# A change to a kernel

A Trainium2 kernel in raw Bass. Each change is traced through the code before it is run; then its result is given, and at the end why.

## The inputs

From the reference program:

~~~python
kernel_name = 'mk_conv_seq_d1_conv_nchw256_r4_8aa79f'
~~~

The reference program's inputs, by name, type and shape:

~~~text
x: float32 [16, 64, 16, 16]
L0_conv_norm1_g: float32 [64]
L0_conv_norm1_b: float32 [64]
L0_conv_in_w: float32 [192, 64]
L0_conv_in_b: float32 [192]
L0_conv_out_w: float32 [64, 64]
L0_conv_out_b: float32 [64]
L0_conv_proj_w: float32 [64, 64]
L0_conv_proj_b: float32 [64]
L0_conv_norm2_g: float32 [64]
L0_conv_norm2_b: float32 [64]
L0_conv_fc1_w: float32 [256, 64]
L0_conv_fc1_b: float32 [256]
L0_conv_fc2_w: float32 [64, 256]
L0_conv_fc2_b: float32 [64]
~~~

## The kernel

This version passes the check below. Parts that the changes do not touch are left out, as marked.

~~~python
from contextlib import ExitStack
import numpy as np
import concourse.bass as bass
from concourse import mybir
F32 = mybir.dt.float32
F32R = mybir.dt.float32r
ALU = mybir.AluOpType
ACT = mybir.ActivationFunctionType
AX = mybir.AxisListType
B, C, HH, WW = 16, 64, 16, 16
WIN, SHIFT = 8, 4
HEADS = 8
D = C // HEADS
HIDDEN = 4 * C
EPS = 1e-6
P = 128
TOK = HH * WW
TILES = B // 2
L = WIN * WIN
BLK = TOK // P
GRP = BLK * 2
SLOTS = 4
RG = SLOTS * D
M2 = HIDDEN // P
STEP = 2 * TOK
STEPS = TILES // 2
ALL = TILES * TOK
QB = 4
VB = 5
AHEAD = 3
# ... lines 31 to 34 left out
E_SPREAD = E_SEL + 8
E_ONES = E_SPREAD + 16
E_SLOT = E_ONES + 2
E_ROW = E_SLOT + SLOTS
# ... lines 39 to 42 left out
def swin_block_kernel(nc, x_tok_d, x_ch_d, early_d, ident_d, late_d, out_d):
    ctx = ExitStack()
    with ctx:
        def sb(name, shape, dtype=F32):
            return ctx.enter_context(nc.sbuf_tensor(name, shape, dtype))
        def bank(name, n=1):
            return ctx.enter_context(nc.psum_tensor(name, [P, n, 512], F32))
        def sem(name):
            return ctx.enter_context(nc.semaphore(name))
# ... lines 52 to 59 left out
        spread16 = early[:, E_SPREAD:E_SPREAD + 16]
        ones2 = early[:, E_ONES:E_ONES + 2]
        slot_mask = early[:, E_SLOT:E_SLOT + SLOTS]
# ... lines 63 to 72 left out
        w_scaled = sb("w_scaled", [P, 3 * C])
        w_qkv = sb("w_qkv", [P, 3 * C])
# ... lines 75 to 82 left out
        zeros = sb("zeros", [P, P])
# ... lines 84 to 88 left out
        xhat = sb("xhat", [P, 2, TOK])
        xn = sb("xn", [P, 2, TOK])
        qk = sb("qk", [P, QB, 2, TOK])
        masked = sb("masked", [P, QB, SLOTS, 2, TOK])
        vz = sb("vz", [P, VB, 2, BLK, HEADS, 4 * D])
        row_max = sb("row_max", [P, 32])
        max_t = sb("max_t", [P, 32])
        max_x = sb("max_x", [P, 2, 512], F32R)
# ... lines 97 to 100 left out
        attn = sb("attn", [P, TOK])
        y_all = sb("y_all", [P, ALL])
        y_sq = sb("y_sq", [P, TOK])
        y_msq = sb("y_msq", [P, BLK, 2])
        y_var = sb("y_var", [P, BLK, 2])
        rstd2 = sb("rstd2", [P, BLK, 2])
        z_all = sb("z_all", [P, ALL])
        hidden = sb("hidden", [P, 2, M2, 2, STEP])
        result = sb("result", [P, 2, STEP])
# ... lines 110 to 117 stand in the diff
        late_loaded = sem("late_loaded")
        xch_loaded = sem("xch_loaded")
        zeros_set = sem("zeros_set")
        half_set = sem("half_set")
        mean_w_set = sem("mean_w_set")
# ... lines 123 to 128 stand in the diff
        w_in_scaled = sem("w_in_scaled")
        w_in_mean_done = sem("w_in_mean_done")
        w_qkv_made = sem("w_qkv_made")
        minus_sel_made = sem("minus_sel_made")
        late_products_done = sem("late_products_done")
        late_weights_made = sem("late_weights_made")
# ... lines 135 to 140 left out
        x_rstd_done = sem("x_rstd_done")
        x_scaled = sem("x_scaled")
        x_transposed = sem("x_transposed")
        xn_copied = sem("xn_copied")
        qk_projected = sem("qk_projected")
        v_projected = sem("v_projected")
        qk_first_copied = sem("qk_first_copied")
# ... lines 148 to 154 stand in the diff
        max_found = sem("max_found")
        max_transposed = sem("max_transposed")
        max_spread = sem("max_spread")
        scores_shifted = sem("scores_shifted")
        probs_done = sem("probs_done")
        values_weighed = sem("values_weighed")
# ... lines 161 to 172 left out
        z_done = sem("z_done")
# ... lines 174 to 178 left out
        stored = [sem(f"stored{s}") for s in range(STEPS)]
        XTOK = [(0, 1), (1, 2), (2, 4), (4, 8)]
        def xtok_load(k):
            return next(i for i, (a, b) in enumerate(XTOK) if a <= k < b)
        def tile_ok(k):
# ... lines 184 to 191 stand in the diff
            return ps_m[:, 1, :] if k < TILES - 2 else ps_u[:, 0, :]
# ... lines 193 to 212 stand in the diff
                sp.dma_start(out_d[:, s * STEP:(s + 1) * STEP], result[:, s % 2]).then_inc(stored[s], 16)
            for s in range(STEPS):
# ... lines 215 to 236 stand in the diff
                pe.wait_ge(xn_copied, k + 1)
                if k >= AHEAD + 3:
                    pe.wait_ge(z_done, k - AHEAD - 2)
# ... lines 240 to 246 stand in the diff
                if k == 0:
                    pe.wait_ge(qk_copied, 1)
                for n in range(BLK):
                    for w in range(2):
# ... lines 251 to 257 stand in the diff
            def project_qkv(k):
                project_qk(k)
                project_v(k)
            def score_unit(ps, base, stationary, k, w, n, g, u):
                b = k % QB
                r = base + RG * g
                t = slice((2 * n + u) * L, (2 * n + u + 1) * L)
                return nc.tensor.matmul(ps[L * u:L * u + L, g, n * TOK:(n + 1) * TOK], qk[r:r + RG, b, w, t],
                                        masked[r:r + RG, b, :, w, t], start=(n == 0), stop=True,
                                        skip_group_check=True, tile_position=(r, L * u))
# ... lines 268 to 276 stand in the diff
                if w == 0:
                    pe.wait_ge(q_masked[k % QB], 64 * (k // QB) + 64)
                if k + w == 0:
                    pe.wait_ge(max_found, 2)
                if k + w >= 1:
                    pe.wait_ge(probs_done, 2 * k + w)
            def scores(k, w):
                scores_ready(k, w)
                for n in range(BLK):
                    for g in range(2):
                        for u in range(2):
                            ins = score_unit(score_bank(k, w), 0, qk, k, w, n, g, u)
                ins.then_inc(scores_done, 1)
            def scores_both(k, w, j, v):
                scores_ready(k, w)
                scores_t_ready(j, v)
                for n in range(BLK):
                    for g in range(2):
                        for u in range(2):
                            ins = score_unit(ps_s, 0, qk, k, w, n, g, u)
                    if n == BLK - 1:
                        ins.then_inc(scores_done, 1)
                    for g in range(2):
                        for u in range(2):
                            score_unit(ps_t, C, qk, j, v, n, g, u)
            def scores_t(j, w):
                scores_t_ready(j, w)
                for n in range(BLK):
                    for g in range(2):
                        for u in range(2):
                            score_unit(ps_t, C, qk, j, w, n, g, u)
            def shift_scores(k, w):
                if w == 0:
                    pe.wait_ge(max_spread, k + 1)
                if k + w == 0:
                    pe.wait_ge(minus_sel_made, 1)
                for g in range(2):
                    ins = nc.tensor.matmul(ps_t[:, g, :], minus_sel[:, 2 * w + g].rearrange("q u j -> q (u j)"),
                                           max_x[:, k % 2, :], start=False, stop=True, skip_group_check=True)
                ins.then_inc(scores_shifted, 1)
            def weigh_values(k, w):
                pe.wait_ge(probs_done, 2 * k + w + 1)
                if w == 0:
# ... lines 320 to 327 stand in the diff
                        for h in range(SLOTS):
                            c = ((g * BLK + n) * SLOTS + h) * L
                            ins = nc.tensor.matmul(u5[32 * h:32 * h + 32, w, n, :, g, :],
                                                   vz[:, k % VB, w, n, SLOTS * g + h, :], probs[:, w, c:c + L],
                                                   start=True, stop=True, tile_position=(0, 32 * h))
                ins.then_inc(values_weighed, 1)
            def project_out(k):
                pe.wait_ge(attn_done, k + 1)
                if k == 0:
                    pe.wait_ge(late_weights_made, 6)
                    pe.wait_ge(w_fc1_made, 1)
                if k >= 1:
                    pe.wait_ge(y_var_done, k)
                o4 = ps_o[:, 0, 0:TOK].rearrange("q (n u i) -> q n u i", n=BLK, u=2)
                for u in range(2):
                    for j in range(4):
                        w, c = j // 2, 32 * (j % 2)
                        ins = nc.tensor.matmul(o4[32 * j:32 * j + 32, :, u, :], w_out[:, u, c:c + 32],
                                               attn[:, w * P:(w + 1) * P], start=True, stop=True, tile_position=(0, 32 * j))
                ins.then_inc(out_projected, 1)
            def y_sum(k):
                pe.wait_ge(y_done, k + 1)
                pe.wait_ge(y_squared, k + 1)
                for n in range(BLK):
                    for s in range(2):
                        for j in range(4):
                            c = n * P + 32 * j
                            src = y_sq[:, c:c + 32] if s else y_all[:, k * TOK + c:k * TOK + c + 32]
                            ins = nc.tensor.matmul(ps_o[32 * j:32 * j + 32, 0, 4 * n + 2 * s:4 * n + 2 * s + 2], src, ones2,
                                                   start=True, stop=True, tile_position=(0, 32 * j))
                ins.then_inc(y_summed, 1)
            def y_spread(k):
                pe.wait_ge(y_rstd_done, k + 1)
                if k < TILES - 2:
                    pe.wait_ge(v_copied, 2 * min(k + AHEAD + 3, TILES))
                elif k == TILES - 2:
                    pe.wait_ge(sums_transposed, TILES)
                else:
                    pe.wait_ge(z_done, k)
                for n in range(BLK):
                    for j in range(4):
                        ins = nc.tensor.matmul(spread_bank(k)[32 * j:32 * j + 32, n * P:(n + 1) * P],
                                               rstd2[:, n, j // 2:j // 2 + 1].to_broadcast([P, 32]), ident,
# ... lines 371 to 377 stand in the diff
                    pe.wait_ge(gelu_done, 2 * (s - 1) + m + 1)
                for w in range(2):
                    r = slice(C * w, C * w + C)
                    ins = nc.tensor.matmul(ps_h[m][:, w, :], w_fc1[r, m * P:(m + 1) * P],
                                           z_all[r, s * STEP:(s + 1) * STEP],
                                           start=True, stop=True, tile_position=(C * w, 0))
                ins.then_inc(fc1_done, 1)
            def fc2(s):
# ... lines 386 to 388 left out
                for m in range(M2):
                    for w in range(2):
                        ins = nc.tensor.matmul(ps_t[C * w:C * w + C, s % 2, :], w_fc2_t[:, m * C:(m + 1) * C],
                                               hidden[:, s % 2, m, w, :], start=(m == 0), stop=(m == M2 - 1),
                                               tile_position=(0, C * w))
# ... lines 394 to 400 stand in the diff
                                     start=True, stop=True)
                for m in range(M2):
                    nc.tensor.matmul(ps_o[:, 0, C + 1 + m:C + 2 + m], w_fc1_t[0:C, m * P:(m + 1) * P],
                                     vec[0:C, B2:B2 + 1], start=True, stop=True)
                nc.tensor.matmul(ps_o[:, 0, C + 3:C + 4], w_v_x, vec[0:C, B1:B1 + 1],
                                 start=True, stop=True).then_inc(late_products_done, 1)
            def fc1_mean():
                pe.wait_ge(w_fc1_scaled, 1)
                nc.tensor.matmul(ps_o[:, 0, TOK:2 * TOK], mean_w[:], w_fc1_s[0:C, :],
                                 start=True, stop=True).then_inc(w_fc1_mean_done, 1)
            def bias_of_v():
                pe.wait_ge(late_weights_made, 5)
                for w in range(2):
                    ins = nc.tensor.matmul(ps_o[C * w:C * w + C, 0, C + 4:C + 5], w_out[:, 0, :], b_v[:],
                                           start=True, stop=True)
                ins.then_inc(late_products_done, 1)
            def first_slot():
# ... lines 418 to 450 stand in the diff
                    x_transpose(t + AHEAD + 1)
                weigh_values(t, 0)
                project_out(t - 1)
                if t >= 2:
                    y_spread(t - 2)
            pe.wait_ge(zeros_set, 1)
            warm_up(8)
# ... lines 458 to 494 stand in the diff
            fc1(3, 1)
            fc2(3)
        @block.vector
        def _(dve):
            def groups(ap):
                return ap.rearrange("q (n c) -> q n c", n=GRP)
            def ln1_stats(k):
                b = k % 2
                dve.wait_ge(xtok_loaded[xtok_load(k)], 16)
                if k >= 2:
                    dve.wait_ge(x_var_done, k - 1)
                for n in range(GRP):
                    c = k * TOK + n * C
                    nc.vector.bn_stats(stats1[:, b, n, :], x_tok[:, c:c + C]).then_inc(x_stats_done, 1)
                dve.wait_ge(x_stats_done, GRP * k + GRP)
                for n in range(GRP):
                    ins = nc.vector.bn_aggr(mv1[:, b, n, :], stats1[:, b, n, :])
                ins.then_inc(x_moments_done, 1)
            def find_max(k, w):
                dve.wait_ge(scores_done, 2 * k + w + 1)
                if k >= 1:
                    dve.wait_ge(max_transposed, k)
# ... lines 517 to 519 left out
            def transpose_max(k):
                dve.wait_ge(max_found, 2 * k + 2)
                if k >= 1:
                    dve.wait_ge(max_spread, k)
                nc.vector.transpose(max_t[:], row_max[:]).then_inc(max_transposed, 1)
            def normalise(k):
# ... lines 526 to 528 left out
                nc.vector.transpose(sums[:].rearrange("q n r -> q (n r)"), ps_u[:, 0, :]).then_inc(sums_transposed, 1)
                dve.wait_ge(sums_transposed, k + 1)
                nc.vector.reciprocal(recip[:], sums[:, :, 2 * D:2 * D + 2]).then_inc(recip_done, 1)
# ... lines 532 to 534 left out
                nc.vector.tensor_tensor(attn_tok[:].rearrange("q n (u d) -> q n u d", u=2),
                                        sums[:, :, 0:2 * D].rearrange("q n (u d) -> q n u d", u=2),
                                        recip[:].unsqueeze(3).to_broadcast([P, 16, 2, D]),
                                        op=ALU.mult).then_inc(attn_scaled, 1)
# ... lines 539 to 542 left out
            def residual(k):
# ... lines 544 to 547 left out
                nc.vector.scalar_tensor_tensor(y_all[:, tokens(k)], ps_o[:, 0, 0:TOK], b_out[:, 0:1], x_ch[:, tokens(k)],
                                               op0=ALU.add, op1=ALU.add).then_inc(y_done, 1)
            def ln2_var(k):
# ... lines 551 to 554 left out
                o = ps_o[:, 0, 0:8].rearrange("q (n s w) -> q n s w", n=BLK, s=2)
                nc.vector.scalar_tensor_tensor(y_var[:], o[:, :, 1, :], EPS, y_msq[:],
                                               op0=ALU.add, op1=ALU.subtract).then_inc(y_var_done, 1)
            def ln2_scale(k):
                dve.wait_ge(y_rstd_spread, k + 1)
                nc.vector.tensor_tensor(z_all[:, tokens(k)], y_all[:, tokens(k)], spread_bank(k)[:, 0:TOK],
                                        op=ALU.mult).then_inc(z_done, 1)
            def mask_k_first(w):
                if w == 0:
                    dve.wait_ge(qk_first_copied, 1)
                else:
                    dve.wait_ge(qk_copied, 1)
                for h in range(3):
                    ins = nc.vector.tensor_scalar(masked[0:C, 0, h, w], qk[C:P, 0, w], slot_mask[C:P, h:h + 1], None,
                                                  op0=ALU.mult)
                ins.then_inc(k_masked_dve, 1)
            def late_weights():
                dve.wait_ge(late_products_done, 1)
                for u in range(2):
                    nc.vector.tensor_scalar(w_out[:, u, :], ps_o[:, 0, 0:C], row_mask[:, u:u + 1], None,
                                            op0=ALU.mult).then_inc(late_weights_made, 1)
                nc.vector.tensor_tensor(b_fc1[:], ps_o[:, 0, C + 1:C + 1 + M2], vec[:, FC1B:FC1B + M2],
                                        op=ALU.add).then_inc(late_weights_made, 1)
                nc.vector.tensor_tensor(b_out[:], ps_o[:, 0, C:C + 1], vec[:, PROJB:PROJB + 1],
                                        op=ALU.add).then_inc(late_weights_made, 1)
                nc.vector.tensor_tensor(b_v[:], ps_o[:, 0, C + 3:C + 4], vec[:, BV:BV + 1],
                                        op=ALU.add).then_inc(late_weights_made, 1)
                nc.vector.tensor_scalar(w_fc1_s[:], w_fc1_t, g2, None, op0=ALU.mult).then_inc(w_fc1_scaled, 1)
            def late_bias():
                dve.wait_ge(late_weights_made, 5)
                dve.wait_ge(late_products_done, 2)
                nc.vector.tensor_tensor(b_out[:], b_out[:], ps_o[:, 0, C + 4:C + 5], op=ALU.add).then_inc(late_weights_made, 1)
                dve.wait_ge(w_fc1_mean_done, 1)
# ... lines 588 to 599 stand in the diff
                if s >= 2:
                    dve.wait_ge(stored[s - 2], 16)
                nc.vector.scalar_tensor_tensor(result[:, s % 2, :], ps_t[:, s % 2, :], vec[:, FC2B:FC2B + 1],
                                               y_all[:, s * STEP:(s + 1) * STEP],
                                               op0=ALU.add, op1=ALU.add).then_inc(result_done, 1)
# ... lines 605 to 611 stand in the diff
                if tile_ok(t - 2):
                    ln2_var(t - 2)
                if tile_ok(t + 1):
# ... lines 615 to 651 stand in the diff
            ln2_var(TILES - 2)
            normalise(TILES - 1)
            ln2_scale(TILES - 2)
            residual(TILES - 1)
            ln2_var(TILES - 1)
            finish(0)
            ln2_scale(TILES - 1)
            finish(1)
            finish(2)
            finish(3)
        @block.scalar
        def _(act):
# ... lines 664 to 679 stand in the diff
                act.wait_ge(b_qk_made, 1)
                for w in range(2):
# ... lines 682 to 699 stand in the diff
                if k >= 1:
                    act.wait_ge(values_weighed, 2 * (k - 1) + w + 1)
                nc.scalar.activation(probs[:, w, :], ps_t[:].rearrange("q g c -> q (g c)"), ACT.Exp).then_inc(probs_done, 1)
            def square_y(k):
                act.wait_ge(y_done, k + 1)
# ... lines 705 to 716 stand in the diff
                    act.wait_ge(y_var_done, k)
                nc.scalar.activation(y_msq[:], ps_o[:, 0, 0:8].rearrange("q (n s w) -> q n s w", n=BLK, s=2)[:, :, 0, :],
                                     ACT.Square).then_inc(y_msq_done, 1)
            def gelu(s, m):
                act.wait_ge(fc1_done, 2 * s + m + 1)
# ... lines 722 to 727 left out
            def slot(t):
                exponentiate(t, 0)
                if tile_ok(t + AHEAD):
                    copy_qk(t + AHEAD)
                    copy_v(t + AHEAD)
                if tile_ok(t - 2):
                    square_mean(t - 2)
                exponentiate(t, 1)
                if tile_ok(t + AHEAD + 1):
                    copy_xn(t + AHEAD + 1)
                if tile_ok(t - 1):
# ... lines 739 to 741 left out
            for i, (a, b) in enumerate(XTOK[2:], 2):
                act.dma_start(x_tok[:, a * TOK:b * TOK], x_tok_d[:, a * TOK:b * TOK]).then_inc(xtok_loaded[i], 16)
                if i == 2:
                    act.dma_start(late[:], late_d).then_inc(late_loaded, 16)
            act.dma_start(x_ch[:], x_ch_d).then_inc(xch_loaded, 16)
            act.wait_ge(early_loaded, 16)
# ... lines 748 to 763 stand in the diff
            copy_v(2)
            exponentiate(0, 1)
            copy_xn(3)
            copy_qk(3)
            copy_v(3)
            copy_xn(4)
            for t in range(1, TILES):
                slot(t)
            square_mean(TILES - 2)
            gelu(0, 0)
            square_y(TILES - 1)
            gelu(0, 1)
            square_mean(TILES - 1)
# ... lines 777 to 780 left out
        def _(pool):
            def groups(ap):
                return ap.rearrange("q (n c) -> q n c", n=GRP)
            def ln1_rstd(k):
                b = k % 2
                pool.wait_ge(x_moments_done, k + 1)
                nc.gpsimd.tensor_scalar(var1[:, b, :], mv1[:, b, :, 1], 1.0, EPS,
                                        op0=ALU.mult, op1=ALU.add).then_inc(x_var_done, 1)
                pool.wait_ge(x_var_done, k + 1)
                nc.gpsimd.tensor_tensor(rstd1[:, b, :], var1[:, b, :], minus_half[:], op=ALU.pow).then_inc(x_rstd_done, 1)
            def ln1_scale(k):
                b = k % 2
                pool.wait_ge(x_rstd_done, k + 1)
                if k >= 2:
                    pool.wait_ge(x_transposed, k - 1)
                nc.gpsimd.tensor_tensor(groups(xhat[:, b, :]), groups(x_tok[:, tokens(k)]),
                                        rstd1[:, b, :].unsqueeze(2).to_broadcast([P, GRP, C]),
                                        op=ALU.mult).then_inc(x_scaled, 1)
            def spread_max(k):
                pool.wait_ge(max_transposed, k + 1)
                if k >= 2:
                    pool.wait_ge(scores_shifted, 2 * (k - 2) + 2)
                nc.gpsimd.tensor_tensor(max_x[:, k % 2, :].rearrange("q (n i) -> q n i", n=16),
                                        max_t[:].unsqueeze(1).to_broadcast([P, 16, 32]),
                                        spread16.unsqueeze(2).to_broadcast([P, 16, 32]),
                                        op=ALU.mult).then_inc(max_spread, 1)
            def ln2_rstd(k):
                pool.wait_ge(y_var_done, k + 1)
                if k >= 1:
                    pool.wait_ge(y_rstd_spread, k)
                nc.gpsimd.tensor_tensor(rstd2[:].rearrange("q n w -> q (n w)"), y_var[:].rearrange("q n w -> q (n w)"),
                                        minus_half[:], op=ALU.pow).then_inc(y_rstd_done, 1)
# ... lines 813 to 824 stand in the diff
            nc.gpsimd.memset(minus_half[:], -0.5).then_inc(half_set, 1)
            zero_masked(1)
# ... lines 827 to 837 stand in the diff
                slot(t)
            ln2_rstd(TILES - 2)
            ln2_rstd(TILES - 1)
def kernel(**inputs):
    import concourse.bacc as bacc
# ... lines 843 to 845 left out
    xr = np.roll(a["x"], (-SHIFT, -SHIFT), (2, 3)).reshape(2, TILES, C, HH // WIN, WIN, WW // WIN, WIN)
# ... lines 847 to 850 left out
    row_ch = (q // D // 2 % 2 * SLOTS + q // 32) * D + q % D
    qk_ch = (q % C // 32 * SLOTS + q % SLOTS) * D + q % 32 // SLOTS
    slot_mask = np.zeros((P, SLOTS), f)
    slot_mask[q, q % SLOTS] = 1
    in_w = np.concatenate([a["in_w"][qk_ch[:C]], a["in_w"][C + qk_ch[:C]], a["in_w"][2 * C:]], 0)
    sel8 = np.zeros((P, 4, 2), f)
    sel8[q, q % 32 // 8, q // L] = -1
    spread16 = np.zeros((P, 8, 2), f)
    spread16[q, q % 8, q // 32 % 2] = 1
    ones2 = np.zeros((P, 2), f)
    ones2[q, q // C] = 1.0 / C
    row_mask = np.zeros((P, 2), f)
    row_mask[q, q // D % 2] = 1
# ... lines 864 to 866 left out
    q_scale = np.where(q < C, float(D) ** -0.5, 1.0).astype(f)
# ... lines 868 to 870 left out
    early = np.concatenate([vecs, sel8.reshape(P, 8), spread16.reshape(P, 16), ones2, slot_mask, row_mask,
# ... lines 872 to 884 left out
    out = np.asarray(r.results[0]["out_d"]).reshape(2, C, TILES, HH // WIN, WW // WIN, WIN, WIN)
    out = out.transpose(0, 2, 1, 3, 5, 4, 6).reshape(B, C, HH, WW)
    return np.roll(out, (SHIFT, SHIFT), (2, 3))
~~~

## The check

Each version is built for the chip and then run in the instruction-level simulator with its race detector on. The run must end, and the outputs must be finite and agree with the reference within bounds. A version can fail by a data race, a semaphore race, a deadlock, NaN or inf, wrong values, a read of memory that it has not written, or a refusal by the build. The simulator fills memory that was never written with NaN and refuses most reads of bytes that still belong to an earlier tile.

## Change 1, to the kernel above

~~~diff
--- before.py
+++ after.py
@@ -110,8 +110,8 @@
         ps_s = bank("ps_s", 2)
         ps_t = bank("ps_t", 2)
         ps_m = bank("ps_m", 2)
-        ps_uo = bank("ps_uo", 2)
-        ps_u, ps_o = ps_uo[:, 0:1, :], ps_uo[:, 1:2, :]
+        ps_u = bank("ps_u")
+        ps_o = bank("ps_o")
         ps_h = [ps_s, ps_m]
         early_loaded = sem("early_loaded")
         ident_loaded = sem("ident_loaded")
@@ -123,6 +123,7 @@
         masked_zeroed = [sem(f"masked_zeroed{i}") for i in range(QB)]
         vz_zeroed = sem("vz_zeroed")
         vz_zeroed_act = sem("vz_zeroed_act")
+        vz_zeroed_dve = sem("vz_zeroed_dve")
         vz_set = sem("vz_set")
         bias_product_done = sem("bias_product_done")
         b_qk_made = sem("b_qk_made")
@@ -148,7 +149,7 @@
         qk_copied = sem("qk_copied")
         v_copied = sem("v_copied")
         k_masked_dve = sem("k_masked_dve")
-        k_masked_act = sem("k_masked_act")
+        k_masked_pool = sem("k_masked_pool")
         k_masked = [sem(f"k_masked{i}") for i in range(QB)]
         q_masked = [sem(f"q_masked{i}") for i in range(QB)]
         scores_done = sem("scores_done")
@@ -184,8 +185,6 @@
             return 0 <= k < TILES
         def tokens(k):
             return slice(k * TOK, (k + 1) * TOK)
-        def proj_bank(k):
-            return ps_uo if k == 1 else ps_m
         def score_bank(k, w):
             return ps_t if k == 0 and w == 1 else ps_s
         def spread_bank(k):
@@ -193,20 +192,20 @@
         block = ctx.enter_context(nc.Block())
         @block.sync
         def _(sp):
-            def mask_heads(k, dst, src, done):
+            def mask_heads(k, dst, src, done, heads=SLOTS):
                 b = k % QB
                 sp.wait_ge(qk_copied, k + 1)
                 if k < QB:
                     sp.wait_ge(masked_zeroed[k], 1)
                 else:
                     sp.wait_ge(scores_shifted, 2 * (k - QB) + 2)
-                for h in range(SLOTS):
+                for h in range(heads):
                     sp.dma_start(masked[dst + h:dst + C:SLOTS, b, h], qk[src + h:src + C:SLOTS, b]).then_inc(done, 16)
             for i, (a, b) in enumerate(XTOK[:2]):
                 sp.dma_start(x_tok[:, a * TOK:b * TOK], x_tok_d[:, a * TOK:b * TOK]).then_inc(xtok_loaded[i], 16)
             mask_heads(0, C, 0, q_masked[0])
             for k in range(1, TILES):
-                mask_heads(k, 0, C, k_masked[k % QB])
+                mask_heads(k, 0, C, k_masked[k % QB], 2 if k == 1 else SLOTS)
                 mask_heads(k, C, 0, q_masked[k % QB])
             for s in range(STEPS):
                 sp.wait_ge(result_done, s + 1)
@@ -215,22 +214,17 @@
                 sp.wait_ge(stored[s], 16)
         @block.tensor
         def _(pe):
-            def warm_up(products):
+            def warm_up(products, ps=ps_t):
                 for _ in range(products):
-                    nc.tensor.matmul(ps_t[:, 0, 0:P], zeros[:], zeros[:], start=True, stop=True)
+                    nc.tensor.matmul(ps[:, 0, 0:P], zeros[:], zeros[:], start=True, stop=True)
             def x_transpose(k):
                 pe.wait_ge(x_scaled, k + 1)
                 if k == 0:
                     pe.wait_ge(ident_loaded, 16)
-                if k == 1:
-                    pe.wait_ge(b_qk_made, 1)
-                    pe.wait_ge(w_qkv_made, 1)
-                if k == 2:
-                    pe.wait_ge(v_copied, 4)
-                if k >= 3:
+                if k >= 1:
                     pe.wait_ge(v_copied, 2 * k)
                 for n in range(BLK):
-                    ins = nc.tensor.transpose(proj_bank(k)[:, 0, n * P:(n + 1) * P],
+                    ins = nc.tensor.transpose(ps_m[:, 0, n * P:(n + 1) * P],
                                               xhat[:, k % 2, n * P:(n + 1) * P], ident)
                 ins.then_inc(x_transposed, 1)
             def project_qk(k):
@@ -240,7 +234,7 @@
                 for w in range(2):
                     r = slice(C * w, C * w + C)
                     for s in range(2):
-                        ins = nc.tensor.matmul(proj_bank(k)[C * s:C * s + C, w, 0:TOK], w_qkv[r, C * s:C * s + C],
+                        ins = nc.tensor.matmul(ps_m[C * s:C * s + C, w, 0:TOK], w_qkv[r, C * s:C * s + C],
                                                xn[r, k % 2, :], start=True, stop=True, tile_position=(C * w, C * s))
                 ins.then_inc(qk_projected, 1)
             def project_v(k):
@@ -251,7 +245,7 @@
                         r = slice(C * w, C * w + C)
                         for u in range(2):
                             t = slice((2 * n + u) * L, (2 * n + u + 1) * L)
-                            ins = nc.tensor.matmul(proj_bank(k)[C * u:C * u + C, w, TOK + n * C:TOK + (n + 1) * C],
+                            ins = nc.tensor.matmul(ps_m[C * u:C * u + C, w, TOK + n * C:TOK + (n + 1) * C],
                                                    xn[r, k % 2, t], w_qkv[r, 2 * C:3 * C],
                                                    start=True, stop=True, tile_position=(C * w, C * u))
                 ins.then_inc(v_projected, 1)
@@ -268,9 +262,12 @@
             def scores_ready(k, w):
                 if k == 0:
                     pe.wait_ge(k_masked_dve, w + 1)
-                    pe.wait_ge(k_masked_act, w + 1)
+                    pe.wait_ge(k_masked_pool, w + 1)
                 elif w == 0:
-                    pe.wait_ge(k_masked[k % QB], 64 * (k // QB) + (64 if k % QB else 0))
+                    pe.wait_ge(k_masked[k % QB], 64 * (k // QB) + (0, 32, 64, 64)[k % QB])
+                if k == 1 and w == 0:
+                    pe.wait_ge(k_masked_dve, 3)
+                    pe.wait_ge(k_masked_pool, 3)
                 if k >= 1:
                     pe.wait_ge(max_found, 2 * k + w)
             def scores_t_ready(k, w):
@@ -320,8 +317,8 @@
                     pe.wait_ge(v_copied, 2 * k + 2)
                     if k >= 1:
                         pe.wait_ge(sums_transposed, k)
-                    if k == 0:
-                        pe.wait_ge(vz_set, 2)
+                    if k in (0, VB - 1):
+                        pe.wait_ge(vz_set, 4 if k else 2)
                 u5 = ps_u[:, 0, :].rearrange("q (w n e g i) -> q w n e g i", w=2, n=BLK, e=2, g=2)
                 for g in range(2):
                     for n in range(BLK):
@@ -371,7 +368,7 @@
                                                start=True, stop=True, tile_position=(0, 32 * j))
                 ins.then_inc(y_rstd_spread, 1)
             def fc1(s, m):
-                pe.wait_ge(z_done, TILES - 2 if s == 0 and m == 1 else 2 * s + 2)
+                pe.wait_ge(z_done, 2 * s + 2)
                 if s == 0:
                     pe.wait_ge(w_fc1_made, 1)
                 if s >= 1:
@@ -394,7 +391,7 @@
                 ins.then_inc(fc2_done, 1)
             def late_products():
                 pe.wait_ge(late_loaded, 16)
-                pe.wait_ge(v_copied, 2)
+                pe.wait_ge(b_qk_made, 1)
                 nc.tensor.matmul(ps_o[:, 0, 0:C], out_w_x, proj_w_t, start=True, stop=True)
                 for w in range(2):
                     nc.tensor.matmul(ps_o[C * w:C * w + C, 0, C:C + 1], proj_w_t, vec[0:C, OUTB:OUTB + 1],
@@ -418,33 +415,34 @@
                 scores_t(0, 0)
                 x_transpose(2)
                 shift_scores(0, 0)
-                late_products()
                 project_qkv(2)
                 scores_both(1, 0, 0, 1)
                 shift_scores(0, 1)
                 x_transpose(3)
                 weigh_values(0, 0)
                 scores(1, 1)
+                project_qkv(3)
                 fc1_mean()
                 bias_of_v()
-                project_qkv(3)
-                x_transpose(4)
             def slot(t):
                 more = tile_ok(t + 1)
                 if more:
                     scores_both(t + 1, 0, t, 0)
                 else:
                     scores_t(t, 0)
+                if t == 1:
+                    x_transpose(AHEAD + 1)
                 shift_scores(t, 0)
+                if t == 1:
+                    weigh_values(0, 1)
                 if tile_ok(t + AHEAD):
                     project_qkv(t + AHEAD)
-                weigh_values(t - 1, 1)
                 if t >= 2:
+                    weigh_values(t - 1, 1)
                     y_sum(t - 2)
                 if more:
                     scores_both(t + 1, 1, t, 1)
                 else:
-                    fc1(0, 0)
                     scores_t(t, 1)
                 shift_scores(t, 1)
                 if tile_ok(t + AHEAD + 1):
@@ -458,37 +456,40 @@
             pe.wait_ge(early_loaded, 16)
             nc.tensor.matmul(ps_o[:, 0, 0:1], w_in_t[0:C, 0:2 * C], vec[0:C, B1:B1 + 1],
                              start=True, stop=True).then_inc(bias_product_done, 1)
-            warm_up(2)
+            warm_up(4)
             pe.wait_ge(mean_w_set, 1)
             pe.wait_ge(w_in_scaled, 1)
             nc.tensor.matmul(ps_u[:, 0, 0:3 * C], mean_w[:], w_scaled[0:C, :],
                              start=True, stop=True).then_inc(w_in_mean_done, 1)
-            warm_up(4)
+            warm_up(6)
             x_transpose(0)
-            warm_up(1)
+            warm_up(2)
             pe.wait_ge(w_qkv_made, 1)
             project_qk(0)
-            warm_up(4)
+            late_products()
+            project_v(0)
+            scores(0, 0)
             x_transpose(1)
-            scores(0, 0)
+            warm_up(2, ps_u)
+            scores(0, 1)
             project_qkv(1)
-            scores(0, 1)
-            project_v(0)
+            warm_up(6, ps_u)
             first_slot()
             for t in range(1, TILES):
                 slot(t)
             weigh_values(TILES - 1, 1)
             y_sum(TILES - 2)
+            fc1(0, 0)
+            y_spread(TILES - 2)
+            project_out(TILES - 1)
             fc1(0, 1)
             fc1(1, 0)
-            y_spread(TILES - 2)
-            project_out(TILES - 1)
+            y_sum(TILES - 1)
             fc2(0)
             fc1(1, 1)
-            y_sum(TILES - 1)
             fc1(2, 0)
+            y_spread(TILES - 1)
             fc2(1)
-            y_spread(TILES - 1)
             fc1(2, 1)
             fc1(3, 0)
             fc2(2)
@@ -588,12 +589,21 @@
                 dve.wait_ge(w_fc1_scaled, 1)
                 nc.vector.tensor_tensor(w_fc1[:], w_fc1_s[:], ps_o[:, 0, TOK:2 * TOK],
                                         op=ALU.subtract).then_inc(w_fc1_made, 1)
-            def set_ones():
-                dve.wait_ge(vz_zeroed, 1)
-                dve.wait_ge(vz_zeroed_act, VB - 1)
-                v = vz[:].rearrange("q b w n h e -> q (b w n h) e")
+            def set_ones(first, last):
+                v = vz[:, first:last].rearrange("q b w n h e -> q (b w n h) e")
                 for u in range(2):
                     nc.vector.memset(v[L * u:L * u + L, :, 2 * D + u:2 * D + u + 1], 1.0).then_inc(vz_set, 1)
+            def spread_max_first():
+                dve.wait_ge(max_transposed, 1)
+                nc.vector.tensor_tensor(max_x[:, 0, :].rearrange("q (n i) -> q n i", n=16),
+                                        max_t[:].unsqueeze(1).to_broadcast([P, 16, 32]),
+                                        spread16.unsqueeze(2).to_broadcast([P, 16, 32]),
+                                        op=ALU.mult).then_inc(max_spread, 1)
+            def mask_k_second():
+                dve.wait_ge(qk_copied, 2)
+                dve.wait_ge(masked_zeroed[1], 1)
+                nc.vector.tensor_scalar(masked[0:C, 1, 2], qk[C:P, 1], slot_mask[C:P, 2:3], None,
+                                        op0=ALU.mult).then_inc(k_masked_dve, 1)
             def finish(s):
                 dve.wait_ge(fc2_done, s + 1)
                 dve.wait_ge(y_done, 2 * s + 2)
@@ -605,7 +615,9 @@
             def slot(t):
                 if tile_ok(t + 1):
                     find_max(t + 1, 0)
-                if tile_ok(t + AHEAD + 2):
+                if t == 0:
+                    late_weights()
+                elif tile_ok(t + AHEAD + 2):
                     ln1_stats(t + AHEAD + 2)
                 if tile_ok(t - 1):
                     normalise(t - 1)
@@ -615,37 +627,44 @@
                     find_max(t + 1, 1)
                     transpose_max(t + 1)
                 if t == 0:
+                    ln1_stats(AHEAD + 2)
                     late_bias()
+                    dve.wait_ge(vz_zeroed, 2)
+                    set_ones(VB - 1, VB)
                 if tile_ok(t - 1):
                     residual(t - 1)
                 if tile_ok(t - 2):
                     ln2_scale(t - 2)
             nc.vector.memset(zeros[:], 0.0).then_inc(zeros_set, 1)
             nc.vector.memset(mean_w[:], 1.0 / C).then_inc(mean_w_set, 1)
-            for b in (0, 3):
-                nc.vector.memset(masked[:, b].rearrange("q h w t -> q (h w t)"), 0.0).then_inc(masked_zeroed[b], 1)
+            nc.vector.memset(masked[:, 0].rearrange("q h w t -> q (h w t)"), 0.0).then_inc(masked_zeroed[0], 1)
+            nc.vector.memset(vz[:, 1].rearrange("q w n h e -> q (w n h e)"), 0.0).then_inc(vz_zeroed_dve, 1)
             ln1_stats(0)
             dve.wait_ge(early_loaded, 16)
             nc.vector.tensor_scalar(w_scaled[:, 0:C], w_in_t[:, 0:C], g1, float(D) ** -0.5,
                                     op0=ALU.mult, op1=ALU.mult)
             nc.vector.tensor_scalar(w_scaled[:, C:3 * C], w_in_t[:, C:3 * C], g1, None,
                                     op0=ALU.mult).then_inc(w_in_scaled, 1)
+            ln1_stats(1)
+            dve.wait_ge(w_in_mean_done, 1)
+            dve.wait_ge(w_in_scaled, 1)
+            nc.vector.tensor_tensor(w_qkv[:], w_scaled[:], ps_u[:, 0, 0:3 * C], op=ALU.subtract).then_inc(w_qkv_made, 1)
             dve.wait_ge(bias_product_done, 1)
             nc.vector.tensor_scalar(b_qk[:], ps_o[:, 0, 0:1], vec[:, BQK:BQK + 1], vec[:, QS:QS + 1],
                                     op0=ALU.add, op1=ALU.mult).then_inc(b_qk_made, 1)
-            dve.wait_ge(w_in_mean_done, 1)
-            dve.wait_ge(w_in_scaled, 1)
-            nc.vector.tensor_tensor(w_qkv[:], w_scaled[:], ps_u[:, 0, 0:3 * C], op=ALU.subtract).then_inc(w_qkv_made, 1)
-            ln1_stats(1)
             ln1_stats(2)
             mask_k_first(0)
             mask_k_first(1)
             find_max(0, 0)
-            ln1_stats(3)
             find_max(0, 1)
             transpose_max(0)
-            late_weights()
-            set_ones()
+            spread_max_first()
+            mask_k_second()
+            ln1_stats(3)
+            dve.wait_ge(vz_zeroed, 1)
+            dve.wait_ge(vz_zeroed_dve, 1)
+            dve.wait_ge(vz_zeroed_act, 2)
+            set_ones(0, VB - 1)
             ln1_stats(4)
             for t in range(TILES):
                 slot(t)
@@ -664,16 +683,13 @@
             def copy_xn(k):
                 act.wait_ge(x_transposed, k + 1)
                 if k >= 2:
-                    act.wait_ge(v_projected, k)
-                nc.scalar.activation(xn[:, k % 2, :], proj_bank(k)[:, 0, 0:TOK], ACT.Copy).then_inc(xn_copied, 1)
+                    act.wait_ge(v_projected, k - 1)
+                nc.scalar.activation(xn[:, k % 2, :], ps_m[:, 0, 0:TOK], ACT.Copy).then_inc(xn_copied, 1)
             def copy_qk(k):
-                if k >= 2:
-                    act.wait_ge(v_projected, k + 1)
-                else:
-                    act.wait_ge(v_projected, 1)
+                act.wait_ge(v_projected, k + 1)
                 if k >= QB:
                     act.wait_ge(scores_shifted, 2 * (k - QB) + 2)
-                nc.scalar.activation(qk[:, k % QB], proj_bank(k)[:, :, 0:TOK], ACT.Identity,
+                nc.scalar.activation(qk[:, k % QB], ps_m[:, :, 0:TOK], ACT.Identity,
                                      bias=b_qk[:, 0:1]).then_inc(qk_copied, 1)
             def copy_qk_first():
                 act.wait_ge(qk_projected, 1)
@@ -682,18 +698,20 @@
                     nc.scalar.activation(qk[:, 0, w], ps_m[:, w, 0:TOK], ACT.Identity,
                                          bias=b_qk[:, 0:1]).then_inc(qk_copied if w else qk_first_copied, 1)
             def copy_v(k):
-                if k == 0:
-                    act.wait_ge(v_projected, 2)
-                if k < VB:
-                    act.wait_ge(vz_zeroed, 1)
-                    act.wait_ge(vz_zeroed_act, VB - 1)
+                act.wait_ge(v_projected, k + 1)
+                if k in (0, VB - 1):
+                    act.wait_ge(vz_zeroed, 2 if k else 1)
+                elif k == 1:
+                    act.wait_ge(vz_zeroed_dve, 1)
+                elif k < VB:
+                    act.wait_ge(vz_zeroed_act, k - 1)
                 if k >= VB:
                     act.wait_ge(values_weighed, 2 * (k - VB) + 2)
                 for u in range(2):
                     r = slice(L * u, L * u + L)
                     nc.scalar.activation(
                         vz[r, k % VB, :, :, :, D * u:D * u + D].rearrange("q w n h d -> q w (n h) d"),
-                        proj_bank(k)[r, :, TOK:TOK + P].rearrange("q w (m d) -> q w m d", d=D),
+                        ps_m[r, :, TOK:TOK + P].rearrange("q w (m d) -> q w m d", d=D),
                         ACT.Copy).then_inc(v_copied, 1)
             def exponentiate(k, w):
                 act.wait_ge(scores_shifted, 2 * k + w + 1)
@@ -705,12 +723,6 @@
                 if k >= 1:
                     act.wait_ge(y_summed, k)
                 nc.scalar.activation(y_sq[:], y_all[:, tokens(k)], ACT.Square).then_inc(y_squared, 1)
-            def mask_k_first():
-                act.wait_ge(qk_copied, 1)
-                act.wait_ge(masked_zeroed[0], 1)
-                for w in range(2):
-                    nc.scalar.activation(masked[0:C, 0, 3, w], qk[C:P, 0, w], ACT.Copy,
-                                         scale=slot_mask[C:P, 3:4]).then_inc(k_masked_act, 1)
             def square_mean(k):
                 act.wait_ge(y_summed, k + 1)
                 if k >= 1:
@@ -748,16 +760,15 @@
             nc.scalar.activation(minus_sel[:].rearrange("q a u j -> q (a u) j"), sel8.unsqueeze(2).to_broadcast([P, 8, L]),
                                  ACT.Copy).then_inc(minus_sel_made, 1)
             act.wait_ge(zeros_set, 1)
-            for b in range(1, VB):
+            for b in (2, 3):
                 nc.scalar.activation(vz[:, b].rearrange("q w n h e -> q (w n h e)"), zeros[:, 0:1].to_broadcast([P, 1024]),
                                      ACT.Copy).then_inc(vz_zeroed_act, 1)
             copy_xn(0)
             copy_qk_first()
-            mask_k_first()
+            copy_v(0)
             copy_xn(1)
             copy_qk(1)
             copy_v(1)
-            copy_v(0)
             copy_xn(2)
             exponentiate(0, 0)
             copy_qk(2)
@@ -813,12 +824,14 @@
             def zero_values(b):
                 nc.gpsimd.memset(vz[:, b].rearrange("q w n h e -> q (w n h e)"), 0.0).then_inc(vz_zeroed, 1)
             def slot(t):
+                if t == 0:
+                    spread_max(1)
                 if tile_ok(t + AHEAD + 2):
                     ln1_rstd(t + AHEAD + 2)
                     ln1_scale(t + AHEAD + 2)
                 if tile_ok(t - 2):
                     ln2_rstd(t - 2)
-                if tile_ok(t + 1):
+                if t >= 1 and tile_ok(t + 1):
                     spread_max(t + 1)
             def zero_masked(b):
                 nc.gpsimd.memset(masked[:, b].rearrange("q h w t -> q (h w t)"), 0.0).then_inc(masked_zeroed[b], 1)
@@ -827,11 +840,35 @@
             zero_masked(2)
             zero_values(0)
             pool.wait_ge(half_set, 1)
-            for k in range(4):
+            for k in range(2):
                 ln1_rstd(k)
                 ln1_scale(k)
             pool.wait_ge(early_loaded, 16)
-            spread_max(0)
+            for w in range(2):
+                if w == 0:
+                    pool.wait_ge(qk_first_copied, 1)
+                else:
+                    pool.wait_ge(qk_copied, 1)
+                pool.wait_ge(masked_zeroed[0], 1)
+                if w == 0:
+                    pool.wait_ge(x_scaled, 2)
+                else:
+                    pool.wait_ge(k_masked_pool, 1)
+                nc.gpsimd.tensor_scalar(masked[0:C, 0, 3, w], qk[C:P, 0, w], slot_mask[C:P, 3:4], None,
+                                        op0=ALU.mult).then_inc(k_masked_pool, 1)
+            pool.wait_ge(k_masked_pool, 2)
+            ln1_rstd(2)
+            ln1_scale(2)
+            pool.wait_ge(x_scaled, 3)
+            pool.wait_ge(qk_copied, 2)
+            pool.wait_ge(masked_zeroed[1], 1)
+            nc.gpsimd.tensor_scalar(masked[0:C, 1, 3], qk[C:P, 1], slot_mask[C:P, 3:4], None,
+                                    op0=ALU.mult).then_inc(k_masked_pool, 1)
+            pool.wait_ge(k_masked_pool, 3)
+            zero_masked(3)
+            ln1_rstd(3)
+            ln1_scale(3)
+            zero_values(VB - 1)
             ln1_rstd(4)
             ln1_scale(4)
             for t in range(TILES):
~~~

### Trace

1. Hunks in order.
- PSUM: `ps_uo` (2 banks) becomes `ps_u` and `ps_o`, one bank each.
- Semaphores: `vz_zeroed_dve` is new, and `k_masked_act` becomes `k_masked_pool`.
- `proj_bank` is gone, so all projections use `ps_m`.
- SP: `mask_heads` takes `heads`, 2 for the K of tile 1.
- PE: `warm_up` takes a bank; the waits of `x_transpose` change; `scores_ready`, `weigh_values` (`vz_set` 2/4), `fc1` (`z_done`) and `late_products` (`b_qk_made`) change; `first_slot`, `slot`, prologue and tail are reordered.
- DVE: `set_ones(first,last)`, `spread_max_first`, `mask_k_second`; slot 0 and the prologue are reordered.
- ACT: the waits of `copy_xn`, `copy_qk` and `copy_v` change, its K mask goes, and it zeroes `vz` 2 and 3 only.
- Pool: K masks for head 3, `zero_masked(3)`, `zero_values(4)`, and `spread_max` from tile 1.

2. PSUM. 2+2+2+1+1 = 8 banks, as before. Every use is `ps_u[:, 0, ...]` or `ps_o[:, 0, ...]`, which fits `[P,1,512]`. Closed.

3. Does `ps_m` survive tiles 0 and 1? PE: `x_transpose(0)`, `project_qk(0)`, `project_v(0)` (waits `qk_copied` 1), then `x_transpose(1)` with `v_copied >= 2`. ACT runs `copy_xn(0)`, `copy_qk_first`, `copy_v(0)` (two increments), `copy_xn(1)`. `x_transpose(1)` therefore starts after the last read of tile 0. `x_transpose(2)` needs 4, and `x_transpose(4)` needs 8, which is `copy_v(3)`. `copy_qk(1)` waits `v_projected` 2, so project_v's writes to the same banks are over.

4. `copy_xn(k)` now waits `v_projected, k - 1`. For k=2 that is 1: `project_v(0)` finished reading `xn[0]`. For k=7 it is 6: tile 5, the same slot. The old k served the old order. Closed.

5. `ps_o`. The bias product is read by the DVE for `b_qk`; `late_products` waits `b_qk_made` 1. `late_weights` reads in DVE slot 0, and until then PE writes nothing to `ps_o`. `fc1_mean` waits `w_fc1_scaled`, issued behind those reads on a queue the Trainium skill's PSUM page calls strict FIFO. `bias_of_v` waits `late_weights_made` 5: two `w_out`, `b_fc1`, `b_out`, `b_v`. `project_out(0)` waits 6 and `w_fc1_made`.

6. `warm_up(2, ps_u)` and `warm_up(6, ps_u)` overwrite the mean product. Its reader increments `w_qkv_made`, on which PE waited before `project_qk(0)`. `weigh_values(0,0)` comes later with `start=True`. Meanwhile `ps_t` holds `scores(0,1)` untouched until `scores_t(0,0)`, which waits `max_found` 2. Closed.

7. K masks of tile 0. DVE writes heads 0..2 and Pool head 3, into `masked[0:C, 0, 3, w]`. Pool waits `qk_first_copied` or `qk_copied` 1, `masked_zeroed[0]` 1, and has `early_loaded` for `slot_mask`. PE waits both counters at w+1. Operands are SBUF with a `[64,1]` pointer scalar on the input's partitions. Output starts at partition 0, input at 64; the Trainium skill does not say that GpSimd forbids this, so a little doubt stays.

8. K masks of tile 1. DMA heads 0,1 give 32; DVE head 2 brings `k_masked_dve` to 3; Pool head 3 brings `k_masked_pool` to 3. PE at (1,0) waits 32, 3, 3. Tile 5: 64+32 = 96, and the DMAs total 32+64 = 96. Tile 4: 64; tiles 6 and 7: 128. Both compute writes wait `masked_zeroed[1]` and `qk_copied` 2. Rows outside the head get value times zero, matching the DMA's untouched zeros. Tile 5's overwrite waits `scores_shifted` 4, after PE's uses.

9. `masked[3]` is zeroed late by Pool; SP waits `masked_zeroed[3]` 1 before either DMA of tile 3. Pool's memset of `masked[1]` and the tensor op after it touch shared bytes; `pool.wait_ge(masked_zeroed[1], 1)` answers the skill's GPSIMD warning about unsynchronised cores.

10. `vz`. Slot 0 by Pool (count 1), slot 1 by DVE, slots 2 and 3 by ACT (1, 2), slot 4 by Pool (count 2). `copy_v` waits: k=0 →1, k=1 → dve 1, k=2 → act 1, k=3 → act 2, k=4 →2. `set_ones(0,4)` waits 1, 1, 2; `set_ones(4,5)` waits 2. It writes column 16 or 17 of each 32, while `copy_v` writes 0..15: disjoint. `weigh_values` waits `vz_set` 2 at k=0 and 4 at k=4; tiles 1 to 3 are covered by 2, and 5 onward reuse set slots.

11. `max_spread` has two incrementing engines. Can Pool's come first? `spread_max(1)` waits `max_transposed` 2; `transpose_max(1)` waits `max_spread` 1, the DVE's own. So 1 is always DVE's and 2 Pool's. `max_x[0]` is rewritten by `spread_max(2)` after `scores_shifted` 2, behind both PE reads. `max_t` is read after `max_transposed` 1. No semaphore race here.

12. Start-up cycle? `scores(0,0)` needs masks from `qk_first_copied` 1. Pool then does tile 2 (`x_transposed` 1) and waits `qk_copied` 2, from `project_qkv(1)` after `scores(0,1)`, which needs only `k_masked_pool` 2, already given. Pool tile 3 needs `x_transposed` 2; tile 4 needs 3, and `x_transpose(2)` waits on `max_found` 2 through `scores_t(0,0)`, `x_scaled` 3 and `v_copied` 4. `shift_scores(0,0)` takes `max_spread` 1 from DVE, not from the busy Pool. DVE `ln1_stats(3)` needs `x_var_done` 2, `ln1_stats(4)` needs 3, `ln1_stats(5)` needs 4: all precede Pool's `spread_max(1)`. No cycle.

13. First slots. `find_max(1,0)` needs `scores_done` 3, issued before `fc1_mean`, so `late_weights` is reached. `find_max(1,1)` needs `scores(1,1)`, also before `fc1_mean`. `late_bias` then meets it. In `slot(1)`, `x_transpose(4)` needs `x_scaled` 5; ACT's `copy_xn(4)` stands before `exponentiate(1,0)`, whose shift follows the transpose. `weigh_values(0,1)` gives `values_weighed` 2, needed by `exponentiate(1,1)` and `normalise(0)`; neither stands before it in a loop. For t=4, `project_qkv(7)` still precedes `weigh_values(3,1)`.

14. Tail: `fc1(0,1)` now waits `z_done` 2 instead of 6 and writes `ps_m`, whose second bank `ln2_scale(5)` reads. Does anything order them? `y_spread(6)` now stands before it and waits `sums_transposed` 8. That increment is from `normalise(7)`, on DVE after slot 7's `ln2_scale(5)`. Its `y_rstd_done` 7 also passes through `y_var_done` 7, from the later `ln2_var(6)`. The VectorE queue is strict FIFO, and a later held operation gives the fence; the read is over. ACT's reads of `ps_m` ended by `v_copied` 16 at `y_spread(5)`.

15. Tail waits. `fc1(0,0)` writes `ps_s` after `max_spread` 8 proved its last read. `project_out(7)` precedes `fc1(0,1)`, and `residual(7)` and `square_y(7)` run before ACT's `gelu(0,1)`. `y_sum(7)` needs `y_squared` 8, available. `fc1(1,0)` needs `gelu_done` 1. `y_spread(7)` needs `z_done` 7 and `y_rstd_done` 8; `fc2(0)` has already been issued, so `finish(0)` cannot bar `ln2_scale(7)`. The waits inside `fc2` are left out and unchanged.

16. Finding. No printed line leaves an access unordered or a count short. The riskiest new access is `fc1(0,1)` into `ps_m` with the weakened `z_done`, closed by `pe.wait_ge(sums_transposed, TILES)` in `y_spread(6)`. The next is Pool's shifted-partition mask. The forecast is a pass.

Verdict before the run: it passes the check (chance of passing: 84 in 100).

### Result

The version passed the check. It also gave the right result on a Trainium2 chip.

## Why change 1 passed

A near version failed with a data race:

~~~text
RaceCondition: Serialization hazard (Pool instruction with Q7 core 4 reading SBUF partitions 64-79 then Pool instruction with Q7 core 0 reading SBUF partitions 64-79): the earlier instruction is Pool instruction #15 and engine Pool is only synchronized with Pool instructions through #14 when the current instruction issues; two Q7 cores both reading, or both writing, the same 16 SBUF partitions at the same time can corrupt data and hang the Pool engine (seen on trn2 hardware). Make the Pool engine wait for the earlier instruction's completion before it issues the current one.
Earlier instruction:
[cut]
~~~

From that version to this one:

~~~diff
--- before.py
+++ after.py
@@ -851,12 +851,19 @@
                     pool.wait_ge(qk_copied, 1)
                 pool.wait_ge(masked_zeroed[0], 1)
+                if w == 0:
+                    pool.wait_ge(x_scaled, 2)
+                else:
+                    pool.wait_ge(k_masked_pool, 1)
                 nc.gpsimd.tensor_scalar(masked[0:C, 0, 3, w], qk[C:P, 0, w], slot_mask[C:P, 3:4], None,
                                         op0=ALU.mult).then_inc(k_masked_pool, 1)
+            pool.wait_ge(k_masked_pool, 2)
             ln1_rstd(2)
             ln1_scale(2)
+            pool.wait_ge(x_scaled, 3)
             pool.wait_ge(qk_copied, 2)
             pool.wait_ge(masked_zeroed[1], 1)
             nc.gpsimd.tensor_scalar(masked[0:C, 1, 3], qk[C:P, 1], slot_mask[C:P, 3:4], None,
                                     op0=ALU.mult).then_inc(k_masked_pool, 1)
+            pool.wait_ge(k_masked_pool, 3)
             zero_masked(3)
             ln1_rstd(3)
~~~

The place most likely to break is Pool's new masks. They read `qk[C:P, ...]`, which starts at partition 64. By the settled map, counted from the operand's start, Q7 core 0 reads partitions 64-79 there. `ln1_scale` reads from partition 0, so its core 4 reads the same 64-79. The rule comes from the message: two cores both reading, or both writing, the same 16 partitions at once can corrupt data and hang Pool, even with no shared bytes.

The near version lacked the added waits. Its message names core 4, then core 0, both reading 64-79. The likely pair is `ln1_scale(1)` and the mask with w = 0, since the message does not name the code. Here `pool.wait_ge(x_scaled, 2)` makes Pool wait for `ln1_scale(1)`.

The other crossings are closed too: `pool.wait_ge(k_masked_pool, 2)` before `ln1_rstd(2)`, `pool.wait_ge(x_scaled, 3)` before the tile 1 mask, and `pool.wait_ge(k_masked_pool, 3)` before the later `ln1_rstd(3)`. (`zero_masked(3)` reads nothing and writes from partition 0, as the mask does, so it is no crossing.) What dropping any one of them alone would do is not run. Between the two tile 0 masks the core maps are equal, so this rule does not require `pool.wait_ge(k_masked_pool, 1)`.

The trace in hindsight. The forecast was right, but by a route that misses the hazard the near version shows. Step 7 lists the masks' waits without `x_scaled` 2 and asks only whether the start partitions are legal. Step 9 takes one memset wait as the answer to unsynchronised cores; shared read partitions are not considered.
Step 12 is false: `scores(0,1)` "needs only `k_masked_pool` 2"; it also waits `k_masked_dve` 2, which `mask_k_first(1)` gives.
Step 14's "a later held operation gives the fence" is a guess.
Step 16 ranks `fc1(0,1)` first and the Pool mask second, without its closing waits.
The pass settles step 7's doubt about operands starting at 64 and 0: it built, and the chip run gave the right result.

To carry over. When a change adds Pool instructions whose operand starts at another partition than its neighbours' operands, map each Q7 core from each operand's own start. Where two cores read, or both write, the same 16 partitions, look for a wait on the earlier instruction's completion, even if no bytes are shared.
